# A change to a kernel

A Trainium2 kernel in raw Bass. Each change is traced through the code before it is run; then its result is given, and at the end why.

## The inputs

From the reference program:

~~~python
kernel_name = 'mk_seq_preln_d2_jaxref_r8_3d6d4e'
~~~

The reference program's inputs, by name, type and shape:

~~~text
L0_attn_x: float32 [1, 2048, 128]
L0_attn_w_qkv: float32 [384, 128]
L0_attn_w_proj: float32 [128, 128]
L0_attn_q_norm_w: float32 [8]
L0_attn_k_norm_w: float32 [8]
L0_ffn_w_freq_real: float32 [128, 128]
L0_ffn_w_freq_imag: float32 [128, 128]
L0_ffn_bias: float32 [128]
L1_attn_Wq: float32 [128, 128]
L1_attn_bq: float32 [128]
L1_attn_Wk: float32 [128, 128]
L1_attn_bk: float32 [128]
L1_attn_Wv: float32 [128, 128]
L1_attn_bv: float32 [128]
L1_attn_Wo: float32 [128, 128]
L1_attn_bo: float32 [128]
L1_attn_stdp: float32 [16]
L1_ffn_Wq: float32 [128, 2560]
L1_ffn_Wkv: float32 [128, 5120]
L1_ffn_Ws: float32 [128, 40]
L1_ffn_Wd: float32 [128, 40]
L1_ffn_Wo: float32 [64, 640]
~~~

## The kernel

This version passes the check below. Parts that the changes do not touch are left out, as marked.

~~~python
from contextlib import ExitStack
import numpy as np
import concourse.bass as bass
from concourse import mybir
F32 = mybir.dt.float32
F32R = mybir.dt.float32r
BF16 = mybir.dt.bfloat16
ALU = mybir.AluOpType
ACT = mybir.ActivationFunctionType
AX = mybir.AxisListType
P = 128
T = 2048
NT = T // P
D = 128
CH = 512
NC = T // CH
TPC = CH // P
H0, D0 = 16, 8
GH = 4
NG = H0 // GH
H1, E1, D1 = 8, 5, 64
TOP = 3
LN_EPS = 1e-5
RMS_EPS = 1e-6
NEG = -1e30
NP0, NP1 = 6, 5
NS = 2
NR = 2
LOW = -3e38
M1 = NT // 2
U1 = NC * M1
ACC = 6
# ... lines 33 to 91 left out
        start, step = u - U1 + first, (last - first) / NT
# ... lines 93 to 120 left out
def paced(preparation, units):
    places = {("q2", 0, c): MAX0[c] for c in range(NC)}
    places |= {("q2", g, NC - 1): units * g + MAX0[-1] for g in range(1, NG)}
    at, knots, costs = 0.0, [(0.0, -30.0)], []
    for step, cost in preparation:
        if step in places:
            knots.append((at, places[step]))
        costs.append(at)
        at += cost
    return [(float(np.interp(a, *zip(*knots))), step) for a, (step, _) in zip(costs, preparation)]
def merge(preparation, units, foreground):
    seq, i = [], 0
    for u in range(2 * units):
        while i < len(preparation) and preparation[i][0] < u / 2:
            seq.append(preparation[i][1])
            i += 1
        seq += foreground(u // 2, u % 2)
    assert i == len(preparation)
    return seq
class Ring:
    def __init__(self, banks, seq, by_dve, by_act):
        self.banks = banks
        self.turn, self.read, self.by_act, self.order = {}, {}, by_act, []
        counts = {True: 0, False: 0}
        for step in seq:
            if step[0] in by_dve + by_act:
                a = step[0] in by_act
                counts[a] += 1
                self.turn[step], self.read[step] = len(self.order), counts[a]
                self.order.append(step)
    def bank(self, step):
        return self.banks[self.turn[step] % len(self.banks)]
def build(nc, A):
    ctx = ExitStack()
    with ctx:
        def sem(name):
            return ctx.enter_context(nc.semaphore(name))
        def sbuf(stack, name, shape, dt=F32):
            return stack.enter_context(nc.sbuf_tensor(name, shape, dt))
        ps = ctx.enter_context(nc.psum_tensor("ps", [P, 8, CH], F32))
# ... lines 161 to 183 left out
        identr = sm("identr", [P, P], F32R)
        maskr = sm("maskr", [P, 2, P], F32R)
# ... lines 186 to 204 left out
        stagev = s0("stagev", [P, 2, NT, GH, 32])
        qT = s0("qT", [P, 2, T], F32R)
        early = ExitStack()
        se = lambda name, shape, dt=F32: sbuf(early, name, shape, dt)
# ... lines 209 to 213 left out
        early.close()
        pbuf0 = s0("pbuf0", [P, NP0, 2, CH])
        xn = s0("xn", [P, NT, D])
        xnT = s0("xnT", [P, T])
# ... lines 218 to 227 left out
        linear.close()
        kM0 = s0("kM0", [P, GH, T], F32R)
        rotating = ExitStack()
        tmp = sbuf(rotating, "tmp", [P, NT, 2 * H0, D0])
        rotating.close()
        kM1 = s0("kM1", [P, GH, T], F32R)
        kM = (kM0, kM1)
        l0.close()
        l1 = ExitStack()
# ... lines 237 to 269 left out
        ranking.close()
        sets.append(operands(1))
        k1T, q1T, q2T, k2T = zip(*sets)
        l1.close()
# ... lines 274 to 301 left out
        s_m = sem("s_m")
        s_sc = sem("s_sc")
        s_exp = sem("s_exp")
        s_av = sem("s_av")
        s_oT = sem("s_oT")
        s_pj = sem("s_pj")
# ... lines 308 to 322 left out
        s_lq = sem("s_lq")
        s_g1 = sem("s_g1")
        s_g2 = sem("s_g2")
        s_whi = sem("s_whi")
        s_wh = sem("s_wh")
        s_gadd = sem("s_gadd")
        s_hik = sem("s_hik")
        s_hiq = sem("s_hiq")
        s_stk = sem("s_stk")
        s_stq = sem("s_stq")
        s_kd = sem("s_kd")
        s_m1 = sem("s_m1")
        s_sc1 = sem("s_sc1")
        s_exp1 = sem("s_exp1")
        s_av1 = sem("s_av1")
        s_den1 = sem("s_den1")
        s_den1s = sem("s_den1s")
        s_oT1 = sem("s_oT1")
        s_onm = sem("s_onm")
        s_z = sem("s_z")
        STEPS0 = [(c, jt) for c in range(NC) for jt in range(TPC * (c + 1))]
        N0 = len(STEPS0)
        LAST0 = [TPC * (c + 1) * (c + 2) // 2 for c in range(NC)]
        def foreground0(u, half):
            if half == 0:
                return [("S", u)] if u < 2 * N0 * NG else []
            seq = []
            k = u // 2 - 2
            if u % 2 == 0 and 0 <= k < N0 * NG:
                seq.append(("V", k))
                if k % N0 + 1 in LAST0:
                    seq.append(("O", k // N0, LAST0.index(k % N0 + 1)))
            k = u // 2 - 4
            if u % 2 and 0 <= k < N0 * NG and k % N0 + 1 in LAST0:
                seq.append(("F", k // N0, LAST0.index(k % N0 + 1)))
            return seq
        def foreground1(u, half):
            seq = [("S", 2 * u + half)] if u < U1 * H1 else []
            if half == 0:
                return seq
            if 0 <= u - 2 < U1 * H1:
                if u % 2:
                    seq += [("V", u - 3), ("V", u - 2)]
                seq.append(("D", u - 2))
                if (u - 1) % M1 == 0:
                    seq.append(("O", (u - 1) // M1 - 1))
            if 0 <= u - 4 < U1 * H1 and (u - 3) % M1 == 0:
                seq.append(("F", (u - 3) // M1 - 1))
            return seq
        after0 = []
        for c in range(NC):
            u = 2 * (N0 * (NG - 1) + LAST0[c] + 3) + 1
            for i, kind in enumerate(("at", "pj", "sd", "ln", "lt", "mix", "sd2", "ln2", "lt2")):
                after0.append((u + 1.8 + 1.6 * i, (kind, c)))
                if c == NC - 1 and kind in ("sd", "sd2"):
                    after0 += [(u + 2.0 + 1.6 * i, ("kv", b)) for b in ((0,) if kind == "sd" else (1, 2))]
            u += 1.8 + 1.6 * 9
            i = 3 * c
            for a, step in enumerate((("lin", i), ("lin", i + 1), ("ex", i), ("el", i), ("lin", i + 2), ("ex", i + 1),
                                      ("el", i + 1), ("ex", i + 2), ("el", i + 2))):
                after0.append((u + 0.8 * a, step))
        after1 = []
        for mc in range(NC * H1 - 1):
            u = M1 * (mc + 1) + 3.6
            after1 += [(u + (0.35 if mc // NC == H1 - 1 else 0.8) * i, ("z", mc, i)) for i in range(TPC + 1)]
        for n in range(NT):
            u = U1 * (H1 - 1) + M1 * (n // TPC + 1) + 3
            after1 += [(u + 3.5 + n % TPC, ("zt", n)), (u + 5 + n % TPC, ("y", n))]
        by_place = lambda steps: sorted(steps, key=lambda p: p[0])
        SEQ0 = merge(by_place(paced(preparation0(), 2 * N0) + after0), 2 * N0 * NG + 36, foreground0)
        NORM = {step: i for i, step in enumerate(
            [s for s in SEQ0 if s[0] in ("sd", "sd2")] + [("sd3", c) for c in range(NC)])}
        assert [s for s in SEQ0 if s[0] in ("pj", "mix")] == [
            ({"sd": "pj", "sd2": "mix"}[s[0]], s[1]) for s in NORM if s[0] != "sd3"]
        SEQ1 = merge(by_place(preparation1() + after1), U1 * H1 + 16, foreground1)
        ring0 = Ring(RING0, SEQ0, ("max", "F", "pj", "mix", "lin"), ("k", "q", "q2", "at", "lt", "lt2"))
# ... lines 399 to 402 left out
        def wait_read(eng, ring, step):
            a, d = (s_read0a, s_read0d) if ring is ring0 else (s_read1a, s_read1d)
            eng.wait_ge(a if step[0] in ring.by_act else d, ring.read[step])
        def wait_turn(eng, ring, step):
            eng.wait_ge(s_turn0 if ring is ring0 else s_turn1, ring.turn[step] + 1)
        def diag(c, jt):
            return max(0, P * (jt - TPC * c))
        SUMS_DVE, SUMS_POOL = [], {}
        for step in SEQ1:
            if step[0] == "proj":
                _, h, n, j = step
                apart = h == 0 and (j == 1 or j == 0 and n < TPC)
                if apart and n % 2 == 0:
                    SUMS_DVE.append(step)
                elif apart or j == 2:
                    SUMS_POOL[step] = len(SUMS_POOL) + 1
        def wait_experts(eng, step):
            _, h, n, j = step
            if step in SUMS_DVE:
                eng.wait_ge(s_gaddv, SUMS_DVE.index(step) + 1)
            else:
                eng.wait_ge(s_gadd, SUMS_POOL[step if step in SUMS_POOL else ("proj", h, n, 2)])
        def wait_chunk_experts(eng, h, c, j):
            for n in (TPC * c + 2, TPC * c + 3):
                if n % 2 or ("proj", h, n, j) in SUMS_DVE:
                    wait_experts(eng, ("proj", h, n, j))
        def ranks(eng, order_after, hs):
            rk = rank[:, :, hs, :]
            for r in range(1, E1):
                lo, hi = slice(0, E1 - r), slice(r, E1)
                b = beats[r][:, :, hs, :]
                order_after(eng.tensor_tensor(rk[:, :, :, lo], rk[:, :, :, lo], b, ALU.add))
                order_after(eng.tensor_tensor(rk[:, :, :, hi], rk[:, :, :, hi], b, ALU.subtract))
            return eng.tensor_scalar(topk[:].rearrange("p n a h e -> p (n a) h e")[:, :, hs, :], rk, TOP - 0.5, None,
                                     ALU.is_lt)
        first, rest = slice(0, GH), slice(GH, H0)
        def heads(i, hs):
            n = hs.stop - hs.start
            hh = slice(H0 * i + hs.start, H0 * i + hs.stop)
            a = qkv[:, :, 0:2 * D].rearrange("p n (h d) -> p n h d", d=D0)[:, :, hh, :]
            w = normw[:, i, :].unsqueeze(1).unsqueeze(1).to_broadcast([P, NT, n, D0])
            cos, sin = (rope[:, :, r, :].unsqueeze(2).to_broadcast([P, NT, n, D0 // 2]) for r in range(2))
            return a, ms[:, :, hh], tmp[:, :, hh, :], w, cos, sin
        def norm_and_rotate(eng, order_after, hs):
            half = D0 // 2
            parts = [heads(i, hs) for i in range(2)]
            for a, m, t, w, cos, sin in parts:
# ... lines 450 to 454 left out
            for a, m, t, w, cos, sin in parts:
                eng.tensor_tensor(t[:, :, :, 0:half], a[:, :, :, 0:half], sin, ALU.mult)
                ins = eng.tensor_tensor(t[:, :, :, half:D0], a[:, :, :, half:D0], sin, ALU.mult)
            order_after(ins)
            for a, m, t, w, cos, sin in parts:
                eng.tensor_tensor(a[:, :, :, 0:half], a[:, :, :, 0:half], cos, ALU.mult)
                ins = eng.tensor_tensor(a[:, :, :, half:D0], a[:, :, :, half:D0], cos, ALU.mult)
            order_after(ins)
            for a, m, t, w, cos, sin in parts:
                eng.tensor_tensor(a[:, :, :, 0:half], a[:, :, :, 0:half], t[:, :, :, half:D0], ALU.subtract)
                ins = eng.tensor_tensor(a[:, :, :, half:D0], a[:, :, :, half:D0], t[:, :, :, 0:half], ALU.add)
            return ins
        def by_expert(queue, eng, mc, i):
            h, c = mc // NC, mc % NC
            if i < TPC:
                n = TPC * c + i
                eng.tensor_tensor(onm[:, i], on[:, i, :].unsqueeze(1).to_broadcast([P, E1, D1]),
                                  topk[:, n, 0, h, :].unsqueeze(2).to_broadcast([P, E1, D1]),
                                  ALU.mult).then_inc(s_onm, 1)
            if i:
                n = TPC * c + i - 1
                queue.wait_ge(s_onm, TPC * mc + i)
                eng.tensor_tensor(z[:, n], z[:, n], onm[:, i - 1], ALU.add).then_inc(s_z, 1)
        block = ctx.enter_context(nc.Block())
        @block.sync
        def _(sp):
            sp.dma_start(x[:], A["x"].rearrange("(n p) d -> p n d", p=P)).then_inc(s_load, 16)
            sp.dma_start(ident[:], A["ident"]).then_inc(s_load, 16)
            sp.dma_start(wqkv[:], A["wqkvT"]).then_inc(s_load, 16)
            sp.dma_start(normw[:, 0, :], A["qnw"].partition_broadcast(P)).then_inc(s_load, 16)
            sp.dma_start(normw[:, 1, :], A["knw"].partition_broadcast(P)).then_inc(s_load, 16)
            sp.dma_start(rope[:], A["rope"].rearrange("(n p) a f -> p n a f", p=P)).then_inc(s_load, 16)
            sp.dma_start(masks[:], A["masks"].rearrange("a p q -> p a q")).then_inc(s_load, 16)
            sp.dma_start(wproj[:], A["wprojT"]).then_inc(s_load, 16)
            sp.dma_start(dft[:], A["dft"].rearrange("a p q -> p a q")).then_inc(s_load, 16)
            sp.dma_start(wfreq[:, 0, :], A["wre"]).then_inc(s_load, 16)
            sp.dma_start(wfreq[:, 1, :], A["wim"]).then_inc(s_load, 16)
            sp.dma_start(bias0[:], A["bias0"].partition_broadcast(P)).then_inc(s_load, 16)
            for i, name in enumerate(["lWq", "lWk", "lWv", "lWo"]):
                sp.dma_start(wlin[:, i, :], A[name]).then_inc(s_load1, 16)
            for i, name in enumerate(["lbk", "lbv", "lbo"]):
                sp.dma_start(blin[:, i, :], A[name].partition_broadcast(P)).then_inc(s_load1, 16)
            sp.dma_start(bqcol[:], A["lbq"].rearrange("(p a) -> p a", a=1)).then_inc(s_load1, 16)
            sp.dma_start(stdp[:, 0, :], A["stdp"].partition_broadcast(P)).then_inc(s_load1, 16)
            sp.dma_start(blockm[:], A["blockm"]).then_inc(s_load1, 16)
            sp.dma_start(wgate[:, 0, :], A["Wd"]).then_inc(s_load1, 16)
            sp.dma_start(wgate[:, 1, :], A["Ws"]).then_inc(s_load1, 16)
            for i in range(3):
                r = min(P, E1 * D1 - P * i)
                sp.dma_start(wout[0:r, i, :], A["Wo"][P * i:P * i + r, :]).then_inc(s_load1, 16)
            sp.dma_start(fold[:], A["fold"]).then_inc(s_load1, 16)
            sp.wait_ge(s_sc, 2 * N0 * NG)
            for h in range(H1):
                if h:
                    sp.wait_ge(s_wh, 3 * h)
                c0 = h * E1 * D1
                sp.dma_start(wraw[:, 0, :], A["Wq"][:, c0:c0 + E1 * D1]).then_inc(s_w, 16)
                for i in range(2):
                    c1 = i * H1 * E1 * D1 + c0
                    sp.dma_start(wraw[:, 1 + i, :], A["Wkv"][:, c1:c1 + E1 * D1]).then_inc(s_w, 16)
            out_v = A["out"].rearrange("(n p) d -> p n d", p=P)
            for c in range(NC):
                wait_read(sp, ring1, ("y", TPC * (c + 1) - 1))
                sp.dma_start(out_v[:, TPC * c:TPC * (c + 1), :], x[:, TPC * c:TPC * (c + 1), :]).then_inc(s_out, 16)
            sp.wait_ge(s_out, 16 * NC)
        @block.tensor
        def _(pe):
            def transpose_tiles(src, ready, count):
                for c in range(NC):
                    pe.wait_ge(ready, count(c))
                    for i in range(TPC):
                        n = TPC * c + i
                        mm = pe.transpose(ps[:, c, P * i:P * (i + 1)], src[:, n, :], ident[:])
                    mm.then_inc(s_tp, 1)
            pe.wait_ge(s_load, 16 * 12)
            transpose_tiles(xn, s_xn, lambda c: c + 1)
            for n in range(NT):
# ... lines 532 to 534 left out
                pe.matmul(ps[:, 4 + n % 4, 0:3 * D], xnT[:, P * n:P * (n + 1)], wqkv[:],
                          start=True, stop=True).then_inc(s_qkv, 1)
            pe.wait_ge(s_qkvev, NT)
            pe.wait_ge(s_const, 1)
            pe.matmul(ps[:, 0, 0:P], wfreq[:, 0, :], dft[:, 0, :], start=True, stop=False)
            pe.matmul(ps[:, 0, 0:P], wfreq[:, 1, :], dft[:, 1, :], start=False, stop=True)
            pe.matmul(ps[:, 1, 0:P], wfreq[:, 1, :], dft[:, 0, :], start=True, stop=False)
            pe.matmul(ps[:, 1, 0:P], wfreq[:, 0, :], ndft[:], start=False, stop=True).then_inc(s_mixw, 1)
            pe.wait_ge(s_mixc, 1)
            pe.matmul(ps[:, 2, 0:P], ab[:, 0, :], dft[:, 0, :], start=True, stop=False)
            pe.matmul(ps[:, 2, 0:P], ab[:, 1, :], ndft[:], start=False, stop=True).then_inc(s_mixw, 1)
            pe.wait_ge(s_mixc, 2)
            def take(ring, step):
                turn = ring.turn[step]
                if turn >= len(ring.banks):
                    wait_read(pe, ring, ring.order[turn - len(ring.banks)])
                return ring.bank(step)
            def chunk_transposes(ring, step, src, rows=P):
                b = take(ring, step)
                for i in range(TPC):
                    mm = pe.transpose(ps[0:rows, b, P * i:P * (i + 1)], src(i), ident[:])
                return mm
            def key_values(c):
                pe.wait_ge(s_exp, 2 * N0 * NG)
                pe.wait_ge(s_lind, 3 * (c + 1))
                for n in range(TPC * c, TPC * (c + 1)):
                    mm = pe.matmul(ps[:, 0, 0:D + 2], kf[:, n, :], vf[:, n, :], start=n == 0, stop=n == NT - 1)
                return mm
            for step in SEQ0:
                kind = step[0]
# ... lines 565 to 569 left out
                elif kind in ("q", "q2"):
                    _, g, c = step
                    pe.wait_ge(s_stageq, g + 1)
                    if kind == "q2":
                        pe.wait_ge(s_m, NC * g + c + 1)
                    chunk_transposes(ring0, step, lambda i: stageq[:, TPC * c + i, :, :].rearrange(
                        "p h r -> p (h r)")).then_inc(s_turn0, 1)
                elif kind == "max":
                    _, g, c, i, b, h, n = step
                    bank = take(ring0, step)
                    wait_read(pe, ring0, ("q", g, c))
                    wait_read(pe, ring0, ("k", g, b))
                    w = P * (i + 1) if b == c else CH
                    it = TPC * c + i
                    for a in range(n):
                        mm = pe.matmul(ps[:, bank, w * a:w * (a + 1)], qT[:, g % 2, P * it:P * (it + 1)],
                                       kM[g % 2][:, h + a, CH * b:CH * b + w], start=a == 0, stop=True,
                                       skip_group_check=n > 1)
                    if n > 1:
                        mm = pe.matmul(ps[:, bank, 0:w * n].rearrange("p (a k) -> p a k", a=n)[:, :, w - P:w], identr[:],
                                       maskr[:, 0, :].unsqueeze(1).to_broadcast([P, n, P]),
                                       start=False, stop=True, skip_group_check=True)
                    mm.then_inc(s_turn0, 1)
                elif kind == "S":
                    u = step[1]
                    g, (c, jt) = u // (2 * N0), STEPS0[u // 2 % N0]
                    off = diag(c, jt)
                    if u >= NS:
                        pe.wait_ge(s_exp, u - NS + 1)
                    wait_read(pe, ring0, ("q2", g, c))
                    wait_read(pe, ring0, ("k", g, c))
                    for i in range(2):
                        h = 2 * (u % 2) + i
                        b = 2 * (u % NS) + i
                        mm = pe.matmul(ps[:, b, off:CH], kM[g % 2][:, h, P * jt:P * (jt + 1)],
                                       qT[:, g % 2, CH * c + off:CH * (c + 1)], start=True, stop=jt < TPC * c)
                        if jt >= TPC * c:
                            mm = pe.matmul(ps[:, b, off:off + P], identr[:], maskr[:, 1, :], start=False, stop=True)
                    mm.then_inc(s_sc, 1)
                elif kind == "V":
                    k = step[1]
                    g, (c, jt) = k // N0, STEPS0[k % N0]
                    off = diag(c, jt)
                    pe.wait_ge(s_stagev, g + 1)
                    pe.wait_ge(s_exp, 2 * k + 2)
                    if jt == 0 and g * NC + c:
                        pe.wait_ge(s_oT, g * NC + c)
                    for h in range(GH):
                        u = 2 * k + h // 2
                        mm = pe.matmul(ps[32 * h:32 * h + 32, ACC, off:CH], stagev[:, g % 2, jt, h, :],
                                       pbuf0[:, u % NP0, h % 2, off:CH], start=jt == 0, stop=jt == TPC * (c + 1) - 1,
                                       tile_position=(0, 32 * h))
                    mm.then_inc(s_av, 1)
                elif kind == "F":
                    _, g, c = step
                    m = g * NC + c
                    pe.wait_ge(s_oT, m + 1)
                    chunk_transposes(ring0, step,
                                     lambda i: oT[:, m % 2, P * i:P * (i + 1)]).then_inc(s_turn0, 1)
                elif kind in ("at", "lt", "lt2"):
                    c = step[1]
                    if kind == "at":
                        wait_read(pe, ring0, ("F", NG - 1, c))
                    else:
                        pe.wait_ge(s_xn, NC + NORM["sd" if kind == "lt" else "sd2", c] + 1)
                    chunk_transposes(ring0, step, lambda i: xn[:, TPC * c + i, :]).then_inc(s_turn0, 1)
                elif kind == "lin":
# ... lines 637 to 640 left out
                    if i % 3 == 0:
                        mm = pe.matmul(ps[:, b, :], wlin[:, 0, :], xnT[:, CH * (i // 3):CH * (i // 3 + 1)],
                                       start=True, stop=True)
                    else:
                        for a in range(2):
                            n = TPC * (i // 3) + 2 * (i % 3 - 1) + a
                            mm = pe.matmul(ps[:, b, 2 * D * a:2 * D * (a + 1)], xnT[:, P * n:P * (n + 1)],
                                           wlin[:, 1:3, :].rearrange("p a d -> p (a d)"), start=True, stop=True)
                    mm.then_inc(s_turn0, 1)
                elif kind == "kv":
                    key_values(step[1])
                elif kind in ("pj", "mix"):
# ... lines 653 to 655 left out
                    for i in range(TPC):
                        n = TPC * c + i
                        mm = pe.matmul(ps[:, b, P * i:P * (i + 1)], xnT[:, P * n:P * (n + 1)],
                                       (wproj if kind == "pj" else mix)[:], start=True, stop=True)
                    mm.then_inc(s_turn0, 1)
            items = 3 * NC
            key_values(NC - 1).then_inc(s_lin, 1)
            pe.wait_ge(s_lind, items + 1)
            def numerators(c):
                if c >= 1:
                    pe.wait_ge(s_lden, c)
                for i in range(TPC):
                    n = TPC * c + i
                    pe.matmul(ps[:, c, P * i:P * (i + 1)], qfT[:, P * n:P * (n + 1)], bd[:, 0, :],
                              start=True, stop=True)
                    mm = pe.matmul(ps[:, 5, H0 * i:H0 * (i + 1)], qfT[:, P * n:P * (n + 1)], bsum[:],
                                   start=True, stop=True)
                mm.then_inc(s_lin, 1)
            def output(c):
# ... lines 675 to 681 left out
                for i in range(TPC):
                    n = TPC * c + i
                    mm = pe.matmul(ps[:, 6 + c % 2, P * i:P * (i + 1)], aT[:, P * n:P * (n + 1)], wlin[:, 3, :],
                                   start=True, stop=True)
                mm.then_inc(s_pj, 1)
            def transposes3(c):
                pe.wait_ge(s_xn, NC + NORM["sd3", c] + 1)
                for i in range(TPC):
                    mm = pe.transpose(ps[:, c, P * i:P * (i + 1)], xn[:, TPC * c + i, :], ident[:])
                mm.then_inc(s_tp, 1)
            def logits(c):
                pe.wait_ge(s_xnT, NC + c + 1)
                for i in range(TPC):
                    n = TPC * c + i
                    mm = pe.matmul(ps[:, 4 + c, 80 * i:80 * (i + 1)], xnT[:, P * n:P * (n + 1)],
                                   wgate[:, :, :].rearrange("p a f -> p (a f)"), start=True, stop=True)
                mm.then_inc(s_g1, 1)
            for c in range(NC + 1):
# ... lines 700 to 711 left out
            for step in SEQ1:
                kind = step[0]
                if kind == "proj":
# ... lines 715 to 717 left out
                    pe.wait_ge(s_xl, n // TPC + 1)
                    o, t = ps[:, bank, 0:E1 * D1], slice(P * n, P * (n + 1))
                    pe.matmul(o, xh[:, t], wh[:, j, :], start=True, stop=False)
                    pe.matmul(o, xh[:, t], wl[:, j, :], start=False, stop=False)
                    pe.matmul(o, xl[:, t], wh[:, j, :], start=False, stop=True).then_inc(s_turn1, 1)
                elif kind == "t":
                    _, h, c, w = step
# ... lines 725 to 727 left out
                elif kind in ("dif", "max"):
# ... lines 729 to 732 left out
                    if kind == "dif":
                        pe.wait_ge(s_kd, NC // 2 * h + p + 1)
                        keys = kd[:, p, :]
                    else:
                        keys = k1T[h % 2][:, CH * (2 * p + 1):CH * (2 * p + 2)]
                    pe.matmul(ps[:, bank, :], q1T[h % 2][:, P * it:P * (it + 1)], keys,
                              start=True, stop=True).then_inc(s_turn1, 1)
                elif kind == "q2":
                    _, h, c = step
                    pe.wait_ge(s_m1, NC * h + c + 1)
                    chunk_transposes(ring1, step, lambda i: sq2[:, i, 0:D1 + 1], D1 + 1).then_inc(s_turn1, 1)
                elif kind == "S":
                    s = step[1]
                    u, i = s // 2, s % 2
                    h, c, m = u // U1, u % U1 // M1, u % M1
                    if s >= NS:
                        pe.wait_ge(s_exp1, s - NS + 1)
                    wait_read(pe, ring1, ("q2", h, c))
                    t = slice(P * (2 * m + i), P * (2 * m + i + 1))
                    q = slice(CH * c, CH * (c + 1))
                    pe.matmul(ps[:, i, :], k1T[h % 2][:, t], q1T[h % 2][:, q], start=True, stop=False)
                    pe.matmul(ps[:, i, :], k2T[h % 2][0:D1 + 1, t], q2T[h % 2][0:D1 + 1, q],
                              start=False, stop=True).then_inc(s_sc1, 1)
                elif kind == "V":
                    u = step[1]
                    h, c, m = u // U1, u % U1 // M1, u % M1
                    pe.wait_ge(s_exp1, 2 * u + 2)
                    if h == 0 and c == 0:
                        wait_experts(pe, ("proj", 0, 2 * m + 1, 2))
                    if m == 0 and h * NC + c:
                        pe.wait_ge(s_oT1, h * NC + c)
                    for i in range(2):
                        mm = pe.matmul(ps[64 * i:64 * i + 64, ACC, :], h_v[:, h % 2, 2 * m + i, :],
                                       pbuf1[:, u % NP1, i, :], start=m == 0, stop=m == M1 - 1,
                                       tile_position=(0, 64 * i))
                    mm.then_inc(s_av1, 1)
                elif kind == "F":
# ... lines 770 to 773 left out
                    for i in range(TPC):
                        t = slice(P * i, P * (i + 1))
                        pe.matmul(ps[:, bank, D1 * i:D1 * (i + 1)], oT[:, m % 2, t], fold[:],
                                  start=i == 0, stop=True, skip_group_check=True)
                    for i in range(TPC):
                        t = slice(P * i, P * (i + 1))
                        o = ps[:, bank, TPC * D1 + i:TPC * D1 + i + 1]
                        mm = pe.matmul(o, den[:, m % 2, 0, t], ones[:], start=False, stop=True, skip_group_check=True)
                    mm.then_inc(s_turn1, 1)
                elif kind == "zt":
# ... lines 784 to 801 left out
        def _(act):
            msg = ms[:].rearrange("p n (a h) -> p n a h", a=2)
            act.wait_ge(s_mv, 1)
            nc.scalar.activation(std[:], meanvar[:, :, 1], ACT.Sqrt, bias=eps[:, 0:1]).then_inc(s_std, 1)
            for c in range(NC):
                act.wait_ge(s_tp, c + 1)
                nc.scalar.activation(xnT[:, CH * c:CH * (c + 1)], ps[:, c, :], ACT.Copy).then_inc(s_xnT, 1)
            for n in range(NT):
                act.wait_ge(s_qkv, n + 1)
                nc.scalar.activation(qkv[:, n, :], ps[:, 4 + n % 4, 0:3 * D], ACT.Copy).then_inc(s_qkvev, 1)
            act.wait_ge(s_ms, 1)
            nc.scalar.activation(msg[:, :, :, 0:GH], msg[:, :, :, 0:GH], ACT.Sqrt, bias=eps[:, 1:2],
                                 scale=1.0 / D0).then_inc(s_rms, 1)
            act.wait_ge(s_mixw, 1)
            nc.scalar.activation(ab[:], ps[:, 0:2, 0:P], ACT.Copy).then_inc(s_mixc, 1)
            act.wait_ge(s_mixw, 2)
            nc.scalar.activation(mix[:], ps[:, 2, 0:P], ACT.Copy, scale=1.0 / D).then_inc(s_mixc, 1)
            act.wait_ge(s_load1, 16 * 16)
            nc.scalar.activation(stdp[:, 1, :], stdp[:, 0, :], ACT.Exp, scale=-1.0).then_inc(s_lina, 1)
            act.wait_ge(s_pconst, 1)
            for step in SEQ0:
                kind = step[0]
                if kind in ("k", "q", "q2"):
                    _, g, c = step
                    wait_turn(act, ring0, step)
                    if g >= 2:
                        act.wait_ge(s_sc, 2 * N0 * (g - 1))
                    b = ring0.bank(step)
                    if kind == "k":
                        if g == 1:
                            act.wait_ge(s_pconst, 2)
                        for h in range(GH):
                            rows = slice(32 * h, 32 * h + 32)
                            ins = nc.scalar.activation(kM[g % 2][rows, h, CH * c:CH * (c + 1)], ps[rows, b, :],
                                                       ACT.Copy)
                        ins.then_inc(s_read0a, 1)
                    else:
                        nc.scalar.activation(qT[:, g % 2, CH * c:CH * (c + 1)], ps[:, b, :],
                                             ACT.Copy).then_inc(s_read0a, 1)
                elif kind == "S":
                    u = step[1]
                    off = diag(*STEPS0[u // 2 % N0])
                    act.wait_ge(s_sc, u + 1)
                    if u >= NP0:
                        act.wait_ge(s_av, (u - NP0) // 2 + 1)
                    b = 2 * (u % NS)
                    nc.scalar.activation(pbuf0[:, u % NP0, :, off:CH], ps[:, b:b + 2, off:CH], ACT.Exp,
                                         scale=float(D0) ** -0.5).then_inc(s_exp, 1)
                elif kind == "O":
                    _, g, c = step
                    m = g * NC + c
                    act.wait_ge(s_av, N0 * g + LAST0[c])
                    if m >= 2:
                        wait_turn(act, ring0, ("F", (m - 2) // NC, (m - 2) % NC))
                    nc.scalar.activation(oT[:, m % 2, :], ps[:, ACC, :], ACT.Copy).then_inc(s_oT, 1)
                elif step == ("rest", 0):
                    act.wait_ge(s_ms, 2)
                    nc.scalar.activation(msg[:, :, :, GH:], msg[:, :, :, GH:], ACT.Sqrt, bias=eps[:, 1:2],
                                         scale=1.0 / D0).then_inc(s_rms, 1)
                elif kind in ("at", "lt", "lt2"):
                    c = step[1]
                    wait_turn(act, ring0, step)
                    nc.scalar.activation(xnT[:, CH * c:CH * (c + 1)], ps[:, ring0.bank(step), :],
                                         ACT.Copy).then_inc(s_read0a, 1)
                elif kind == "ex":
                    i = step[1]
                    if i % 3 == 0:
                        wait_read(act, ring0, ("lin", i))
                    else:
                        act.wait_ge(s_lq, i - i // 3)
                    w = 2 * D if i % 3 else CH
                    nc.scalar.activation(lt[:, i % 2, 0, 0:w], lt[:, i % 2, 0, 0:w], ACT.Exp).then_inc(s_lina, 1)
            def cast_weights(h):
                act.wait_ge(s_w, 48 * (h + 1))
                for j in range(3):
                    if h:
                        wait_turn(act, ring1, ("proj", h - 1, NT - 1, j))
                    nc.scalar.activation(wh[:, j, :], wraw[:, j, :], ACT.Copy).then_inc(s_whi, 1)
            cast_weights(0)
            def tokens(c):
                act.wait_ge(s_tp, NC + c + 1)
                q = slice(CH * c, CH * (c + 1))
                nc.scalar.activation(xh[:, q], ps[:, c, :], ACT.Copy)
                nc.scalar.activation(xnT[:, q], ps[:, c, :], ACT.Copy).then_inc(s_xnT, 1)
# ... lines 886 to 893 left out
            for c in range(NC):
                act.wait_ge(s_g1, c + 1)
                nc.scalar.activation(gate[:, TPC * c:TPC * (c + 1)].rearrange("p n a h e -> p (n a h e)"),
                                     ps[:, 4 + c, 0:80 * TPC], ACT.Exp, scale=-1.0).then_inc(s_g2, 1)
            for step in SEQ1:
                kind = step[0]
# ... lines 900 to 916 left out
                elif kind == "t":
                    _, h, c, w = step
                    wait_turn(act, ring1, step)
                    if h >= 2:
                        act.wait_ge(s_sc1, 2 * U1 * (h - 1))
                    rows, q = slice(0, D1 if w == 1 else P), slice(CH * c, CH * (c + 1))
                    if w == 2:
                        nc.scalar.activation(q2T[h % 2][0:D1, q], ps[0:D1, ring1.bank(step), :], ACT.Copy)
                    nc.scalar.activation((k1T, k2T, q1T)[w][h % 2][rows, q],
                                         ps[rows, ring1.bank(step), :], ACT.Copy).then_inc(s_read1a, 1)
                elif kind == "dif":
                    i = SLOT1[step[1:]]
# ... lines 929 to 938 left out
                elif kind == "S":
                    s = step[1]
                    u, i = s // 2, s % 2
                    act.wait_ge(s_sc1, s + 1)
                    if u >= NP1 and i == 0:
                        act.wait_ge(s_av1, u - NP1 + 1)
                        act.wait_ge(s_den1, u - NP1 + 1)
                    nc.scalar.activation(pbuf1[:, u % NP1, i, :], ps[:, i, :], ACT.Exp,
                                         scale=float(D1) ** -0.5).then_inc(s_exp1, 1)
                elif kind == "O":
                    m = step[1]
# ... lines 950 to 963 left out
        def _(dve):
            v = nc.vector
            order = [0]
            def link(ins):
                order[0] += 1
                ins.then_inc(s_dve, 1)
                dve.wait_ge(s_dve, order[0])
            def statistics(first, count):
                for n in range(first, first + count):
                    ins = v.bn_stats(stats[:, n, :], x[:, n, :])
                link(ins)
                for n in range(first, first + count):
                    ins = v.bn_aggr(meanvar[:, n, :], stats[:, n, :])
                ins.then_inc(s_mv, 1)
            def norm(first, count):
                for n in range(first, first + count):
                    ins = v.tensor_scalar(xn[:, n, :], x[:, n, :], meanvar[:, n, 0:1], rstd[:, n:n + 1],
                                          ALU.subtract, ALU.mult)
                    if n % TPC == TPC - 1:
                        ins.then_inc(s_xn, 1)
# ... lines 984 to 990 left out
            norm(0, NT)
            v.tensor_copy(identr[:], ident[:])
            v.tensor_copy(maskr[:], masks[:])
            v.memset(maskb[:, 0:CH - P], 0.0)
            v.tensor_copy(maskb[:, CH - P:CH], masks[:, 0, :])
            v.tensor_scalar(ndft[:], dft[:, 1, :], -1.0, None, ALU.mult).then_inc(s_const, 1)
            dve.wait_ge(s_qkvev, NT)
            def squares(hs):
                for i in range(2):
                    a, _, t, _, _, _ = heads(i, hs)
                    ins = v.tensor_tensor(t, a, a, ALU.mult)
                link(ins)
                for i in range(2):
                    _, m, t, _, _, _ = heads(i, hs)
                    ins = v.tensor_reduce(m, t, AX.X, ALU.add)
                ins.then_inc(s_ms, 1)
# ... lines 1007 to 1014 left out
            for step in SEQ0:
# ... lines 1016 to 1044 left out
                elif kind == "max":
# ... lines 1046 to 1048 left out
                    sc = ps[:, ring0.bank(step), 0:w * n]
                    if b == c and n == 1:
                        v.tensor_tensor_reduce(sc, sc, maskb[:, CH - w:CH], 1.0, LOW, ALU.add, ALU.max,
                                               accum_out=mxp[:, i, h, b:b + 1]).then_inc(s_read0d, 1)
# ... lines 1053 to 1064 left out
                elif kind == "F":
                    _, g, c = step
                    wait_turn(dve, ring0, step)
                    if g or c:
                        wait_read(dve, ring0, ("F", g, c - 1) if c else ("F", g - 1, NC - 1))
                    o = ps[:, ring0.bank(step), :].rearrange("p (n h r) -> p n h r", n=TPC, h=GH)
                    link(v.reciprocal(rden[:].unsqueeze(3), o[:, :, :, D0:D0 + 1]))
                    dst = xn[:, TPC * c:TPC * (c + 1), 32 * g:32 * (g + 1)].rearrange("p n (h d) -> p n h d", d=D0)
                    v.tensor_tensor(dst, o[:, :, :, 0:D0], rden[:].unsqueeze(3).to_broadcast([P, TPC, GH, D0]),
                                    ALU.mult).then_inc(s_read0d, 1)
                elif kind in ("pj", "mix"):
                    c = step[1]
                    xc = x[:, TPC * c:TPC * (c + 1), :]
                    wait_turn(dve, ring0, step)
                    if kind == "mix":
                        dve.wait_ge(s_b0, c + 1)
                    v.tensor_tensor(xc, ps[:, ring0.bank(step), :].rearrange("p (n d) -> p n d", n=TPC), xc,
                                    ALU.add).then_inc(s_read0d, 1)
                    wait_read(dve, ring0, step)
                    statistics(TPC * c, TPC)
                elif kind in ("ln", "ln2"):
                    c = step[1]
                    wait_read(dve, ring0, ("at" if kind == "ln" else "lt", c))
                    dve.wait_ge(s_rstd, NORM["sd" + kind[2:], c] + 1)
                    norm(TPC * c, TPC)
                elif kind == "lin":
                    i = step[1]
                    wait_turn(dve, ring0, step)
                    if i == 0:
                        dve.wait_ge(s_stagev, NG)
                        dve.wait_ge(s_sc, 2 * N0 * (NG - 1))
                        dve.wait_ge(s_load1, 16 * 16)
                        v.memset(vf[:, :, D:D + 1], 1.0)
                        v.memset(vf[:, :, D + 1:D + 2], 0.0)
                    if i >= 2:
                        dve.wait_ge(s_lind, i - 1)
                    b = ring0.bank(step)
                    if i % 3 == 0:
                        v.tensor_scalar(lt[:, i % 2, 0, :], ps[:, b, :], bqcol[:, 0:1], 0.0, ALU.add, ALU.min)
                        v.tensor_scalar(lt[:, i % 2, 1, :], ps[:, b, :], bqcol[:, 0:1], 0.0, ALU.add,
                                        ALU.max).then_inc(s_read0d, 1)
                        continue
                    n = TPC * (i // 3) + 2 * (i % 3 - 1)
                    kv = ps[:, b, :].rearrange("p (n a d) -> p n a d", n=2, a=2)
                    z0, z1 = (lt[:, i % 2, a, 0:2 * D].rearrange("p (n d) -> p n d", n=2) for a in range(2))
                    bk, bv = (blin[:, a, :].unsqueeze(1).to_broadcast([P, 2, D]) for a in range(2))
                    v.tensor_tensor(z1, kv[:, :, 0, :], bk, ALU.add)
                    v.tensor_tensor(vf[:, n:n + 2, 0:D], kv[:, :, 1, :], bv, ALU.add).then_inc(s_read0d, 1)
                    wait_read(dve, ring0, step)
                    link(v.tensor_scalar(z0, z1, 0.0, None, ALU.min))
                    v.tensor_scalar(z1, z1, 0.0, None, ALU.max).then_inc(s_lq, 1)
                elif kind == "el":
                    i = step[1]
                    dve.wait_ge(s_lina, i + 2)
                    if i % 3 == 0:
# ... lines 1120 to 1139 left out
            def quotients(c):
                dve.wait_ge(s_lin, 2 + c)
                ld = lden[:, c % 2]
                v.tensor_scalar(ld, ps[:, 5, 0:TPC * H0].rearrange("p (n h) -> p n h", n=TPC), 1e-6, None,
                                ALU.add).then_inc(s_lden, 1)
                dve.wait_ge(s_lden, c + 1)
                link(v.reciprocal(ld, ld))
                v.tensor_tensor(a_n[:, TPC * c:TPC * (c + 1), :].rearrange("p n (h d) -> p n h d", d=D0),
                                ps[:, c, :].rearrange("p (n h d) -> p n h d", n=TPC, h=H0),
                                ld.unsqueeze(3).to_broadcast([P, TPC, H0, D0]), ALU.mult).then_inc(s_lind, 1)
            def residual(c):
                dve.wait_ge(s_pj, c + 1)
                dve.wait_ge(s_bo, c + 1)
                xc = x[:, TPC * c:TPC * (c + 1), :]
                ins = v.tensor_tensor(xc, ps[:, 6 + c % 2, :].rearrange("p (n d) -> p n d", n=TPC), xc, ALU.add)
                ins.then_inc(s_res, 1)
                dve.wait_ge(s_res, c + 1)
                statistics(TPC * c, TPC)
# ... lines 1158 to 1167 left out
            def gates(h):
                cols = gate[:, :, :, h, :]
                link(v.reciprocal(cols, cols))
                link(v.tensor_tensor(cols, cols, topk[:, :, :, h, :], ALU.mult))
            def sum_experts(step):
                _, h, n, j = step
                wait_read(dve, ring1, step)
                v.tensor_reduce(h_qk[:, j, n, :], gt[:, n % 2, j].rearrange("p e d -> p d e"), AX.X,
                                ALU.add).then_inc(s_gaddv, 1)
# ... lines 1177 to 1183 left out
            for step in SEQ1:
                kind = step[0]
                if kind == "gates":
                    dve.wait_ge(s_sig, 1)
                    dve.wait_ge(s_pconst, 3)
                    link(ranks(v, link, slice(0, 1)))
                    gates(0)
                elif kind == "ranks":
                    ranks(v, link, slice(*step[1:])).then_inc(s_rank, 1)
                elif kind == "gate":
                    dve.wait_ge(s_rank, 1 if step[1] < 4 else 2)
# ... lines 1195 to 1270 left out
        def _(pool):
            g_ = nc.gpsimd
            order = [0]
            def link(ins):
                order[0] += 1
                ins.then_inc(s_pool, 1)
                pool.wait_ge(s_pool, order[0])
# ... lines 1278 to 1286 left out
            def deviation(step):
                tiles = slice(TPC * step[1], TPC * (step[1] + 1))
                pool.wait_ge(s_mv, 2 + NORM[step])
                link(g_.tensor_scalar(rstd[:, tiles], meanvar[:, tiles, 1], LN_EPS, None, ALU.add))
                g_.tensor_tensor(rstd[:, tiles], rstd[:, tiles], power[:], ALU.pow).then_inc(s_rstd, 1)
            for step in SEQ0:
# ... lines 1293 to 1298 left out
                elif step[0] == "stagek":
                    g = step[1]
                    if g >= 2:
                        pool.wait_ge(s_av, N0 * (g - 1))
                    gv = qkv[:, :, 2 * D + 32 * g:2 * D + 32 * (g + 1)].rearrange("p n (h d) -> p n h d", d=D0)
                    g_.tensor_copy(stagev[:, g % 2, :, :, 0:D0], gv).then_inc(s_stagev, 1)
# ... lines 1305 to 1324 left out
            def split_weights(h):
                for j in range(3):
                    pool.wait_ge(s_whi, 3 * h + j + 1)
                    g_.tensor_tensor(wl[:, j, :], wraw[:, j, :], wh[:, j, :].bitcast(F32),
                                     ALU.subtract).then_inc(s_wh, 1)
# ... lines 1330 to 1389 left out
_INPUTS = {
# ... lines 1391 to 1395 left out
_TRANSPOSED = {"wqkvT": "L0_attn_w_qkv", "wprojT": "L0_attn_w_proj", "lWq": "L1_attn_Wq", "lWk": "L1_attn_Wk",
# ... lines 1397 to 1411 left out
def kernel(**inputs):
# ... lines 1413 to 1421 left out
    aps = {k: nc.dram_tensor(f"in_{k}", a.shape, mybir.dt.from_np(a.dtype), kind="ExternalInput").ap()
           for k, a in arrays.items()}
    aps["out"] = nc.dram_tensor("out_0", (T, D), F32, kind="ExternalOutput").ap()
# ... lines 1425 to 1428 left out
~~~

## The check

Each version is built for the chip and then run in the instruction-level simulator with its race detector on. The run must end, and the outputs must be finite and agree with the reference within bounds. A version can fail by a data race, a semaphore race, a deadlock, NaN or inf, wrong values, a read of memory that it has not written, or a refusal by the build. The simulator fills memory that was never written with NaN and refuses most reads of bytes that still belong to an earlier tile.

## Change 1, to the kernel above

~~~diff
--- before.py
+++ after.py
@@ -344,16 +344,17 @@
         N0 = len(STEPS0)
         LAST0 = [TPC * (c + 1) * (c + 2) // 2 for c in range(NC)]
         def foreground0(u, half):
-            if half == 0:
-                return [("S", u)] if u < 2 * N0 * NG else []
             seq = []
+            k = u // 2
+            if (u % 2, half) == (0, 0):
+                if k < N0 * NG:
+                    seq.append(("S", k))
+                if 1 <= k <= N0 * NG:
+                    seq.append(("V", k - 1))
+                    if (k - 1) % N0 + 1 in LAST0:
+                        seq.append(("O", (k - 1) // N0, LAST0.index((k - 1) % N0 + 1)))
             k = u // 2 - 2
-            if u % 2 == 0 and 0 <= k < N0 * NG:
-                seq.append(("V", k))
-                if k % N0 + 1 in LAST0:
-                    seq.append(("O", k // N0, LAST0.index(k % N0 + 1)))
-            k = u // 2 - 4
-            if u % 2 and 0 <= k < N0 * NG and k % N0 + 1 in LAST0:
+            if (u % 2, half) == (1, 1) and 0 <= k < N0 * NG and k % N0 + 1 in LAST0:
                 seq.append(("F", k // N0, LAST0.index(k % N0 + 1)))
             return seq
         def foreground1(u, half):
@@ -371,7 +372,7 @@
             return seq
         after0 = []
         for c in range(NC):
-            u = 2 * (N0 * (NG - 1) + LAST0[c] + 3) + 1
+            u = 2 * (N0 * (NG - 1) + LAST0[c] + 1) + 1
             for i, kind in enumerate(("at", "pj", "sd", "ln", "lt", "mix", "sd2", "ln2", "lt2")):
                 after0.append((u + 1.8 + 1.6 * i, (kind, c)))
                 if c == NC - 1 and kind in ("sd", "sd2"):
@@ -503,7 +504,7 @@
                 r = min(P, E1 * D1 - P * i)
                 sp.dma_start(wout[0:r, i, :], A["Wo"][P * i:P * i + r, :]).then_inc(s_load1, 16)
             sp.dma_start(fold[:], A["fold"]).then_inc(s_load1, 16)
-            sp.wait_ge(s_sc, 2 * N0 * NG)
+            sp.wait_ge(s_sc, N0 * NG)
             for h in range(H1):
                 if h:
                     sp.wait_ge(s_wh, 3 * h)
@@ -591,20 +592,23 @@
                                        start=False, stop=True, skip_group_check=True)
                     mm.then_inc(s_turn0, 1)
                 elif kind == "S":
-                    u = step[1]
-                    g, (c, jt) = u // (2 * N0), STEPS0[u // 2 % N0]
+                    k = step[1]
+                    g, (c, jt) = k // N0, STEPS0[k % N0]
                     off = diag(c, jt)
-                    if u >= NS:
-                        pe.wait_ge(s_exp, u - NS + 1)
+                    if k:
+                        pe.wait_ge(s_exp, 2 * k)
                     wait_read(pe, ring0, ("q2", g, c))
                     wait_read(pe, ring0, ("k", g, c))
-                    for i in range(2):
-                        h = 2 * (u % 2) + i
-                        b = 2 * (u % NS) + i
-                        mm = pe.matmul(ps[:, b, off:CH], kM[g % 2][:, h, P * jt:P * (jt + 1)],
-                                       qT[:, g % 2, CH * c + off:CH * (c + 1)], start=True, stop=jt < TPC * c)
-                        if jt >= TPC * c:
-                            mm = pe.matmul(ps[:, b, off:off + P], identr[:], maskr[:, 1, :], start=False, stop=True)
+                    keys, queries = slice(P * jt, P * (jt + 1)), slice(CH * c + off, CH * (c + 1))
+                    for h in range(GH):
+                        if jt < TPC * c:
+                            rows = slice(32 * h, 32 * h + 32)
+                            mm = pe.matmul(ps[:, h, :], kM[g % 2][rows, h, keys], qT[rows, g % 2, queries],
+                                           start=True, stop=True, tile_position=(32 * h, 0))
+                        else:
+                            pe.matmul(ps[:, h, off:CH], kM[g % 2][:, h, keys], qT[:, g % 2, queries],
+                                      start=True, stop=False)
+                            mm = pe.matmul(ps[:, h, off:off + P], identr[:], maskr[:, 1, :], start=False, stop=True)
                     mm.then_inc(s_sc, 1)
                 elif kind == "V":
                     k = step[1]
@@ -825,7 +829,7 @@
                     _, g, c = step
                     wait_turn(act, ring0, step)
                     if g >= 2:
-                        act.wait_ge(s_sc, 2 * N0 * (g - 1))
+                        act.wait_ge(s_sc, N0 * (g - 1))
                     b = ring0.bank(step)
                     if kind == "k":
                         if g == 1:
@@ -839,14 +843,14 @@
                         nc.scalar.activation(qT[:, g % 2, CH * c:CH * (c + 1)], ps[:, b, :],
                                              ACT.Copy).then_inc(s_read0a, 1)
                 elif kind == "S":
-                    u = step[1]
-                    off = diag(*STEPS0[u // 2 % N0])
-                    act.wait_ge(s_sc, u + 1)
-                    if u >= NP0:
-                        act.wait_ge(s_av, (u - NP0) // 2 + 1)
-                    b = 2 * (u % NS)
-                    nc.scalar.activation(pbuf0[:, u % NP0, :, off:CH], ps[:, b:b + 2, off:CH], ACT.Exp,
-                                         scale=float(D0) ** -0.5).then_inc(s_exp, 1)
+                    k = step[1]
+                    off = diag(*STEPS0[k % N0])
+                    act.wait_ge(s_sc, k + 1)
+                    if k >= NP0 // 2:
+                        act.wait_ge(s_av, k - NP0 // 2 + 1)
+                    for i in range(2):
+                        nc.scalar.activation(pbuf0[:, (2 * k + i) % NP0, :, off:CH], ps[:, 2 * i:2 * i + 2, off:CH],
+                                             ACT.Exp, scale=float(D0) ** -0.5).then_inc(s_exp, 1)
                 elif kind == "O":
                     _, g, c = step
                     m = g * NC + c
@@ -1092,7 +1096,7 @@
                     wait_turn(dve, ring0, step)
                     if i == 0:
                         dve.wait_ge(s_stagev, NG)
-                        dve.wait_ge(s_sc, 2 * N0 * (NG - 1))
+                        dve.wait_ge(s_sc, N0 * (NG - 1))
                         dve.wait_ge(s_load1, 16 * 16)
                         v.memset(vf[:, :, D:D + 1], 1.0)
                         v.memset(vf[:, :, D + 1:D + 2], 0.0)
~~~

### Trace

1. The diff, in order.
 - `foreground0`: S steps are indexed by k (one per (c, jt), four heads) instead of u. S(k), V(k-1) and O sit at u = 2k, half 0; F sits at u = 2k+5, half 1.
 - `after0`: base `LAST0[c] + 1` instead of `+ 3`, so those steps come 4 units earlier.
 - sync: the wraw load waits for `s_sc` at `N0 * NG`.
 - PE "S": banks 0 to 3, one head each, waits `s_exp >= 2*k`; off-diagonal blocks use 32-row operands with `tile_position=(32 * h, 0)`.
 - ACT "k"/"q"/"q2": threshold `N0 * (g - 1)`.
 - ACT "S": two exps per k into `pbuf0` slots (2k+i)%6.
 - DVE "lin": threshold `N0 * (NG - 1)`.

2. Counts. `LAST0` = [4, 12, 24, 40], N0 = 40, NG = 4, so k runs 0 to 159. `mm.then_inc(s_sc, 1)` now fires once per k, for a total of 160. `s_exp` gains two per k, for a total of 320. `s_av` stays at one per k, total 160. `key_values` waits for `s_exp` at `2 * N0 * NG` = 320, which is reached and still means the last exp. The sync wait for 160 means every S, as 320 did before. The lin wait for 120 means all S of groups 0 to 2, the same event as the old 240.

3. Does each slot order agree with its reuse wait? First trips: PE S(0) has no exp wait; ACT exp(0) waits `s_sc >= 1`, writes slots 0 and 1, and `s_exp` becomes 2. PE S(1) waits for 2, then V(0) waits `s_exp >= 2`. Exps of k=1 take slots 2 and 3, those of k=2 take 4 and 5. At k=3 slots 0 and 1 return; `act.wait_ge(s_av, k - NP0 // 2 + 1)` is `s_av >= 1`, so V(0) has finished. At k=80 the slots are 160%6 = 4 and 5, last used by k=77, and the wait is 78, V(77) finished. At k=159 the slots are 0 and 1, last used by k=156, and the wait is 157. V reads slot `(2k + h // 2) % NP0`, half `h % 2`; exp i takes banks 2i and 2i+1, which hold heads 2i and 2i+1. The mapping agrees.

4. Can S(k) overwrite scores still being read? `pe.wait_ge(s_exp, 2 * k)` covers both exps of k-1, so banks 0 to 3 are idle at every S(k) with k > 0. At k = 0 the earlier readers of banks 0 to 2 finished by `s_mixc` = 2, and the ACT `xnT` copy from bank 3 precedes, on a strict FIFO, the `qkv` copies behind `s_qkvev`. The old u=0 and u=1 needed the same banks. After the last S, bank 0 is taken by kv only behind 320.

5. The row-tiled matmuls. For h = 3: lhsT = `kM[g % 2][96:128, 3, keys]`, 32 x 128; rhs = `qT[96:128, g % 2, queries]`, 32 x 512; output is 128 partitions by 512 fp32, exactly one bank. Both operands start at partition 96, matching row tile 96, and the output starts at partition 0, matching column 0. The Trainium skill page on TensorE demands precisely that match at 0/32/64/96. `off` is 0 when jt < 4c, so the query slice has width 512.
 Danger: the PSUM page says different row tiles must not write one bank at the same time. Each head has its own bank h, so the four concurrent tiles hit four banks. A following V goes to bank 6 and ring steps use `RING0`, as before; the next write to bank h is behind the exp wait.
 The increment is only on h = 3. The TensorE page states that matmuls complete in program order even across tiles, so `s_sc` covers all four.

6. Are the values unchanged? The k evacuation writes `kM[g % 2][rows, h, ...]` for rows 32h to 32h+31 only, and q comes from `"p h r -> p (h r)"` with 32 columns per head. Head h's keys and queries, with any shift column inside the 32, share those rows. Full-height contraction on other rows had to contribute nothing for the old scores to be per head, and the diagonal branch still uses it. Dropping those rows gives the same sum. The diagonal branch starts over `off:CH` and then adds the mask onto `off:off + P` with start=False in the same bank, as before. V and exp both use the same `off`.

7. Cycle check on the new order. PE: S(k), V(k-1); ACT: exp(k), O(k-1). Take the chunk end k-1 = 3: PE S(4) waits for 8, V(3) waits for 8; ACT exp(4) waits `s_sc` 5 and `s_av` 2, then O(0,0) waits `s_av` 4, supplied by V(3). PE S(5) waits for 10, supplied by exp(4), which is before O. V(4) has jt = 0 and waits `s_oT` 1, supplied by O(0,0), whose needs are all earlier. No cycle. The V write to bank 6 is thus held until O has read it.
 F for k=3 is at u=11, O at u=8. O(m) waits for the turn of F(m-2). The shortest gap is m-2 at chunk 3 and m at chunk 1 of the next group: O 12 steps later, 24 units, after an F delayed by 3. That F precedes.

8. Preparation against the foreground. The first S of (g, c) stays at u = 2k, half 0, so q2 and k precede it as before. For g = 2, k/q evacuation waits for `s_sc` 40, all S of group 0; the last of these now stands at u=78 instead of 79, so it is no later in the sequence. `stagek` waits for `s_av` N0*(g-1), and V moved 2 units earlier, so that producer also moved only forward. V's own `s_stagev` comes from the stagek step, whose keys are needed by the S before it. `preparation0` is partly left out; this argument uses only relative order.

9. `after0`. For c = 0 the base is 2*(120+4+1)+1 = 251, and F(3,0), k=123, is at 2*125+1 = 251. "at" at 252.8 follows it. For c = 3 the base is 323, as is F(3,3), and the last el is at 323+16.2+6.4 = 345.6, below 356, so merge's assertion holds. kv(0) at 328.2 is after the last S and V (u=318, 320), and needs el(2) at 273.6. kv(2) at 334.6 needs chunk 2's el at 313.6. kv(1) is at that same 334.6 and needs 289.6. The pj/mix and sd order shifts uniformly. Ring turns are recomputed from the merged list, so `take`, `wait_turn` and `wait_read` follow the new F places.

10. Overlaid memory after the earlier shift. Could lin(0) at 267.2 write over live group 2 operands? It waits for `s_sc` 120 and `s_stagev` 4, and its PE matmul follows F(3,0), hence all V of group 2. Group 3 uses `kM1` and the odd slots. The exact placement of lt, kf and vf is not printed; the printed waits denote the same events as before. `pbuf0` lies over the closed `early` buffers and its first write is still exp(0), behind q2(0,0). F(0,0) writes `xn` at 11 instead of 15; its initial readers fed the qkv that everything here depends on. `oT` reuse is guarded by the turn of F(m-2).

11. Weighing. Counts, slots, banks and engine order all close. The riskiest new access is the set of four concurrent row-tiled writes to PSUM, closed by `ps[:, h, :]`, a separate bank per row tile, and by `pe.wait_ge(s_exp, 2 * k)`. Remaining doubt lies in unprinted overlays behind the earlier `after0` and in builder rules for float32r row tiles. The forecast is that the version passes.

Verdict before the run: it passes the check (chance of passing: 85 in 100).

### Result

The version passed the check. It also gave the right result on a Trainium2 chip.

## Why change 1 passed

A near version deadlocked:

~~~text
DeadlockException: Deadlock detected!
simulate(): machine quiescent with 63 timeline(s) still parked — deadlock:
  core 0 I-15327: parked on SemWait { wait: SyncWait { sync_type: semaphore, id: 102, ant_name: Some("s_w"), wait_mode: sem_ge_imm, wait_value: Some(48), wait_reg: None }, receive_overhead_ns: 8 }
  core 0 I-20126: parked on SemWait { wait: SyncWait { sync_type: semaphore, id: 133, ant_name: Some("s_pj"), wait_mode: sem_ge_imm, wait_value: Some(1), wait_reg: None }, receive_overhead_ns: 11 }
[cut]
~~~

From that version to this one:

~~~diff
--- before.py
+++ after.py
@@ -505,5 +505,5 @@
                 sp.dma_start(wout[0:r, i, :], A["Wo"][P * i:P * i + r, :]).then_inc(s_load1, 16)
             sp.dma_start(fold[:], A["fold"]).then_inc(s_load1, 16)
-            sp.wait_ge(s_sc, 2 * N0 * NG)
+            sp.wait_ge(s_sc, N0 * NG)
             for h in range(H1):
                 if h:
~~~

The likeliest break is a consumer of `s_sc` left at the old count. PE "S" now increments once per k, so the semaphore ends at `N0 * NG` = 160, not 320. The passing version has `sp.wait_ge(s_sc, N0 * NG)`, met by the last S, and the wraw loads follow. The ACT and DVE thresholds were halved in the same way: `N0 * (g - 1)` and `N0 * (NG - 1)`.

The near version kept `2 * N0 * NG` = 320 in sync. That value can never be reached, so the loads that increment `s_w` never issue. The message shows a wait on `s_w` for 48, which is `act.wait_ge(s_w, 48 * (h + 1))` with h = 0 in `cast_weights(0)`. The wait on `s_pj` for 1 is `dve.wait_ge(s_pj, c + 1)` in `residual(0)`. It is likely downstream of the stalled ACT queue, but part of `output` is left out. The sync wait itself is not in the printed part of the message; the one-line diff identifies it.

The rule comes from the code: a threshold above the total of all increments never passes. The new PSUM writes hold because each row tile has its own bank, `ps[:, h, :]`, and reuse waits for `s_exp` at `2 * k`. The PSUM page of the Trainium skill forbids different row tiles in one bank at once. The reported chip run also gave the right result.

The trace in hindsight. The forecast was right. Step 2 decided it: `s_sc` totals 160, and the sync wait for 160 is met by the last S. Step 3 settles the `pbuf0` slots, and step 5 the banks of the row tiles. Steps 8 and 10 leaned on partly unprinted preparation order and memory overlays, and step 11 left the builder's rules for float32r row tiles open; the pass settles those doubts for the build and the simulator, and the chip run shows a right result there. Step 2 did not spell out that too high a sync threshold would starve `s_w`.

To carry over. When a change makes one increment cover what two covered, recount the semaphore's final value and check every wait on it across all queues, including a DMA queue that only gates a later phase.
